# A change to a kernel

A Trainium2 kernel in raw Bass. Each change is traced through the code before it is run; then its result is given, and at the end why.

## The inputs

From the reference program:

~~~python
kernel_name = 'mk_xattn_ffn_d2_seqx_r8_64a6a6'
~~~

The reference program's inputs, by name, type and shape:

~~~text
x: float32 [4, 512, 128]
ctx_1024: float32 [4, 32, 128]
mask_BxS2_bf1: bool [4, 32]
L0_xattn_Wq: float32 [128, 128]
L0_xattn_bq: float32 [128]
L0_xattn_Wk: float32 [128, 128]
L0_xattn_bk: float32 [128]
L0_xattn_Wv: float32 [128, 128]
L0_xattn_bv: float32 [128]
L0_xattn_Wo: float32 [128, 128]
L0_xattn_bo: float32 [128]
L0_ffn_router_w: float32 [8, 128]
L0_ffn_w1: float32 [8, 128, 512]
L0_ffn_w2: float32 [8, 512, 128]
L1_xattn_Wq: float32 [128, 128]
L1_xattn_bq: float32 [128]
L1_xattn_Wk: float32 [128, 128]
L1_xattn_bk: float32 [128]
L1_xattn_Wv: float32 [128, 128]
L1_xattn_bv: float32 [128]
L1_xattn_Wo: float32 [128, 128]
L1_xattn_bo: float32 [128]
L1_ffn_router_w: float32 [128, 8]
L1_ffn_router_b: float32 [8]
L1_ffn_w1: float32 [8, 128, 1024]
L1_ffn_b1: float32 [8, 1024]
L1_ffn_w2: float32 [8, 512, 128]
L1_ffn_b2: float32 [8, 128]
~~~

## The kernel

This version passes the check below. Parts that the changes do not touch are left out, as marked.

~~~python
from contextlib import ExitStack
import numpy as np
import concourse.bass as bass
from concourse import mybir
from concourse.alu_op_type import AluOpType as ALU
ACT = mybir.ActivationFunctionType
F32 = mybir.dt.float32
F16 = mybir.dt.float16
BF16 = mybir.dt.bfloat16
I32 = mybir.dt.int32
U8 = mybir.dt.uint8
AX = mybir.AxisListType.X
P = 128
BATCH, SEQ, DIM = 4, 512, 128
KEYS, HEADS = 32, 16
HD = DIM // HEADS
TOKENS = BATCH * SEQ
TILES = TOKENS // P
GROUP = SEQ // P
GROUPS = TILES // GROUP
GW = GROUP * P
EXPERTS = 8
HID = 512
CH = HID // P
HK = HEADS * KEYS
HPC = P // KEYS
VW = HPC * (HD + 1)
BLOCK = 4
EPS = 1e-5
SCALE = float(HD) ** -0.5
FILL = -1e8 / SCALE
TOPK = (2, 1)
HOTS_ACT = (8, 4)
HOTS_CHUNK = 4
CONSTS = 21
SLOT_TILES = tuple(k * TILES + EXPERTS - 1 for k in TOPK)
MAXT = max(SLOT_TILES)
FBLOCK = 2 * BLOCK
RING = (2 * BLOCK, BLOCK)
MAXI = -(-MAXT // FBLOCK) * FBLOCK + BLOCK
DMA = 16
CREDIT = BLOCK
def ready(eng, sem, count):
    eng.wait_ge(sem, count + CREDIT)
def free(eng, sem, count):
    eng.wait_ge(sem, count + CREDIT)
def settle(eng, sem):
    eng.sem_inc(sem, 1)
def pipelined(eng, n, stages, block=BLOCK, head=None, tail=None):
    most = max(lag for lag, _ in stages)
    lead = -(-most // block)
    def steps(b, count):
        for s in range(count):
            for lag, emit in stages:
                item = b * block + (s - lag)
                if isinstance(item, int) and not 0 <= item < n:
                    continue
                emit(item, (s - lag) % block, b + (s - lag) // block)
            if head and isinstance(b, int) and b == 0:
                head(s)
            if tail and isinstance(b, int) and b * block + s >= n:
                tail(b * block + s - n)
    for b in range(lead):
        steps(b, block)
    full = n // block
    with eng.Fori(lead, full) as b:
        steps(b, block)
    steps(full, n - full * block + most)
def landed_in_ring(L, u, g):
    return g * (FBLOCK // RING[L]) + u // RING[L] + 1
def hot_order(L):
    return [*range(HOTS_ACT[L], TOPK[L] * TILES), *range(HOTS_ACT[L])]
def positive(eng, sem, count):
    if count > 0:
        eng.wait_ge(sem, count)
def build(nc, a, out):
    ctx = ExitStack()
    with ctx:
        def sb(name, shape, dt=F32):
            return ctx.enter_context(nc.sbuf_tensor(name, shape, dt))
        def sem(name):
            return ctx.enter_context(nc.semaphore(name))
        def cols(t, i, w=P):
            return t[:, bass.ds(i * w, w)]
        xn_dram = nc.dram_tensor("xn_rows", [TOKENS, DIM], F32, kind="Internal").ap()
        xx_dram = nc.dram_tensor("xn_x_rows", [TOKENS, 2 * DIM], F32, kind="Internal").ap()
        y_dram = nc.dram_tensor("expert_rows", [2 * TOKENS, DIM], F32, kind="Internal").ap()
        out_rows = out.rearrange("b s d -> (b s) d")
        x = sb("x", [P, TILES * DIM])
        ident = sb("ident", [P, P])
        headmask = sb("headmask", [P, HEADS])
        groupmask = sb("groupmask", [P, HPC])
        before = sb("before", [P, P], F16)
        ones16 = sb("ones16", [P, P], F16)
        onesb = sb("onesb", [P, P], BF16)
        iota_row = sb("iota_row", [P, P], F16)
        iota_tiles = sb("iota_tiles", [P, MAXT], F16)
        tile_no = sb("tile_no", [P, MAXT])
        prefer = sb("prefer", [P, EXPERTS])
        steps128 = sb("steps128", [P, TILES])
        token1 = sb("token1", [P, 2 * TILES])
        carry = sb("carry", [P, EXPERTS * TILES])
        ones8 = sb("ones8", [P, EXPERTS])
        eps = sb("eps", [P, 1])
        minus_half = sb("minus_half", [P, 1])
        minus_one = sb("minus_one", [P, 1])
        table_use = sb("table_use", [P, 1])
        ctx_sb = sb("ctx_sb", [P, DIM])
        ctxT = sb("ctxT", [P, P])
        ybuf = sb("ybuf", [P, 2 * 2 * GW])
        wload, ctxrep, vrows = (ybuf[:, k * GW:(k + 1) * GW] for k in range(3))
        wq, wk, wv, wo, kT = [], [], [], [], []
        bq, bk, bv, bo, kbd, vaug = [], [], [], [], [], []
        for L in range(2):
            wq.append(sb(f"wq{L}", [P, DIM]))
            wk.append(sb(f"wk{L}", [P, DIM]))
            wv.append(sb(f"wv{L}", [P, DIM]))
            wo.append(sb(f"wo{L}", [P, DIM]))
            kT.append(sb(f"kT{L}", [P, P]))
            bq.append(sb(f"bq{L}", [P, 1]))
            bk.append(sb(f"bk{L}", [P, 1]))
            bv.append(sb(f"bv{L}", [P, DIM]))
            bo.append(sb(f"bo{L}", [P, DIM]))
            kbd.append(sb(f"kbd{L}", [P, BATCH * HK]))
            vaug.append(sb(f"vaug{L}", [P, BATCH * CH * VW]))
        mask8 = sb("mask8", [P, P], U8)
        maskf = sb("maskf", [P, P])
        maskrow = sb("maskrow", [1, BATCH * HK], BF16)
        rw_in = sb("rw_in", [EXPERTS, DIM])
        rw = [sb("rw0", [P, EXPERTS]), sb("rw1", [P, EXPERTS])]
        rb = sb("rb", [P, EXPERTS])
        WC = (HID, 2 * HID + 2 * CH)
        w1 = [sb("w1_0", [P, EXPERTS * WC[0]]), sb("w1_1", [P, EXPERTS * WC[1]])]
        w_ring = sb("w_ring", [P, 2 * WC[1]])
        w2 = [sb("w2_0", [P, EXPERTS * HID]), sb("w2_1", [P, EXPERTS * HID])]
        b1_in = sb("b1_in", [EXPERTS * 2 * CH, P])
        b2 = sb("b2", [P, EXPERTS * DIM])
        bst = sb("bst", [P, TILES * 6])
        mv = sb("mv", [P, TILES * 2])
        bst2 = sb("bst2", [P, GROUP * 6])
        mv2 = sb("mv2", [P, GROUP * 2])
        vareps, rstd, minus_mean, nbias = (sb(n, [P, TILES]) for n in ("vareps", "rstd", "minus_mean", "nbias"))
        vareps2, rstd2, mr2, nbias2 = (sb(n, [P, TILES]) for n in ("vareps2", "rstd2", "mr2", "nbias2"))
        xn = sb("xn", [P, 2 * GW])
        xT = sb("xT", [P, TOKENS])
        xb = sb("xb", [P, BLOCK * DIM])
        qT = sb("qT", [P, 2 * P])
        mx = sb("mx", [P, 2 * HEADS])
        shifted = sb("shifted", [P, 2 * HK])
        probs = sb("probs", [P, 2 * HK])
        probsT = sb("probsT", [P, 2 * HK])
        rsum = sb("rsum", [P, 2 * HEADS])
        heads_out = sb("heads_out", [P, 2 * DIM])
        headsT = sb("headsT", [P, 2 * P])
        TE = TILES * EXPERTS
        lg = sb("lg", [P, TE])
        gexp = sb("gexp", [P, TILES])
        red = sb("red", [P, 8, TILES])
        tmp = sb("tmp", [P, TE])
        tmp2 = sb("tmp2", [P, TE])
        oh = [sb("oh0", [P, TE]), sb("oh1", [P, TE])]
        oh16 = sb("oh16", [P, TE], F16)
        tot = sb("tot", [P, TE])
        incl = sb("incl", [P, TE])
        slotmat = sb("slotmat", [P, TE])
        cmp = sb("cmp", [P, EXPERTS * TILES])
        etile = sb("etile", [P, 4, EXPERTS])
        cmpj = sb("cmpj", [P, MAXT * EXPERTS])
        etabf = sb("etabf", [P, MAXT])
        etab = [sb("etab0", [P, MAXT], I32), sb("etab1", [P, MAXT], I32)]
        gate = [sb("gate0", [P, TILES]), sb("gate1", [P, TILES])]
        slotf = sb("slotf", [P, 2 * TILES])
        slot = [sb("slots_0", [P, 2 * TILES], I32), sb("slots_1", [P, 2 * TILES], I32)]
        slot_r = sb("slot_r", [P, 2 * TILES], I32)
        slot_j = sb("slot_j", [P, 2 * TILES], I32)
        rowf = sb("rowf", [P, 2 * TILES])
        rowhot = xT[:, :].bitcast(F16)
        away = sb("away", [P, 2 * P])
        colhot = sb("colhot", [P, 2 * TILES * MAXT], F16)
        tabf = sb("tabf", [P, 3 * MAXT])
        gidx = [sb("gidx0", [P, MAXI], I32), sb("gidx1", [P, MAXI], I32)]
        sidx = [sb("sidx0", [P, MAXI], I32), sb("sidx1", [P, MAXI], I32)]
        idx_ring = sb("idx_ring", [P, 2 * BLOCK], I32)
        idx2_ring = sb("idx2_ring", [P, 2 * BLOCK], I32)
        rows = sb("rows", [P, BLOCK * 2 * DIM])
        slotsT = sb("slotsT", [P, 2 * P])
        sig, hidT = shifted, probsT
        xkeep = sb("xkeep", [P, BLOCK * DIM])
        yout = xb
        psA = ctx.enter_context(nc.psum_tensor("psA", [P, 4 * 512], F32))
        psB = ctx.enter_context(nc.psum_tensor("psB", [P, 2 * 512], F32))
        psX = ctx.enter_context(nc.psum_tensor("psX", [P, 512], F32))
        psL = ctx.enter_context(nc.psum_tensor("psL", [P, 512], F32))
        def b1_column(r, c):
            return w_ring[:, r * WC[1] + 2 * HID + c:r * WC[1] + 2 * HID + c + 1]
        def ps_scores(r):
            return psA[:, r * 512:r * 512 + HK]
        def ps_logits(g):
            return psX if g == GROUPS - 1 else psL
        def ps_probsT(r):
            return psA[:, (2 + r) * 512:(2 + r) * 512 + HK]
        ps_out = psB[:, 0:CH * VW]
        ps_oT, ps_y = psB[:, 512:512 + P], psB[:, 512 + P:512 + P + DIM]
        ps_slots, ps_rows = [psX[:, 0:P], psL[:, 0:P]], [psB[:, 0:DIM], psB[:, 512:512 + DIM]]
        ps_q = psX[:, 0:P]
        ps_group = [[psA[:, 0:512]] + [psL[:, :]] * (GROUPS - 1), [psA[:, 0:512], psA[:, 512:2 * 512]] * 2]
        setup_banks = [psA[:, k * 512:k * 512 + P] for k in range(4)] + [psB[:, 0:P], psB[:, 512:512 + P],
                                                                         psX[:, 0:P], psL[:, 0:P]]
        in_x = [sem(f"in_x{g}") for g in range(GROUPS)]
        in_ctx, in_wk, in_wv, in_w0, in_w1, in_b0, in_bo, in_small, in_router = map(sem, (
            "in_ctx", "in_wk", "in_wv", "in_w0", "in_w1", "in_b0", "in_bo", "in_small", "in_router"))
        in_e0, in_e1, in_bias = map(sem, ("in_e0", "in_e1", "in_bias"))
        consts, zeroed, ident_ready = sem("consts"), sem("zeroed"), sem("ident_ready")
        ps_set, sb_set = sem("ps_set"), sem("sb_set")
        gates_ready, terms = sem("gates_ready"), sem("terms")
        rw_ps, rw_ready = sem("rw_ps"), sem("rw_ready")
        kT_ready, keys_ready, rep_ready = sem("kT_ready"), sem("keys_ready"), sem("rep_ready")
        mask_ready, kbd_ready = sem("mask_ready"), [sem("kbd0_ready"), sem("kbd1_ready")]
        vaug_ready = [sem("vaug0_ready"), sem("vaug1_ready")]
        mrow_ready = sem("mrow_ready")
        vchain = sem("vchain")
        stat, mv_ready, pchain = sem("stat"), sem("mv_ready"), sem("pchain")
        nb_ready, xT_ps, xT_ready = sem("nb_ready"), sem("xT_ps"), sem("xT_ready")
        xn_ready = [sem("xn_ready_act"), sem("xn_ready_dve")]
        logit, x_mixed, x_half = sem("logit"), sem("x_mixed"), sem("x_half")
        y_in, y_scaled = [sem("y_in0"), sem("y_in1")], sem("y_scaled")
        stored, stored_x = [sem("stored0"), sem("stored1")], sem("stored_x")
        names = ["q_ps", "qT", "s_ps", "mx", "sh", "p", "pT_ps", "pT", "o_ps", "rs", "o", "oT_ps", "oT", "y_ps",
                 "x1", "xb", "stat2", "mv2", "veps2", "rstd2", "mr2", "nb2"]
        A = {n: sem(n) for n in names}
        landed = sem("landed")
        fnames = ["idx", "idx2", "keep", "w", "T_ps", "xT", "h_ps", "act", "hid", "y_ps", "y"]
        F = [{n: sem(f"f_{n}_{L}") for n in fnames} for L in range(2)]
        gathered = [[sem(f"gathered{L}_{u}") for u in range(RING[L])] for L in range(2)]
        written = [[sem(f"written{L}_{u}") for u in range(BLOCK)] for L in range(2)]
        R = [{n: sem(f"r_{n}_{L}") for n in ("gap", "exp", "onehot", "prefix", "hots", "table", "experts",
                                     "slots", "away", "hots_act", "columns", "tokens")}
             for L in range(2)]
        waited = {n: sem(f"waited_{n}") for n in ("gpsimd", "vector")}
# ... lines 240 to 243 left out
            "vector": ("mx", "sh", "rs", "o", "x1", "stat2", "mv2"),
        }
        expert_makers = {
            "gpsimd": ((), ()), "tensor": (("T_ps", "h_ps", "y_ps"),) * 2,
            "scalar": (("xT", "hid", "y"), ("xT", "act")), "vector": (("idx", "idx2", "w"), ("idx", "idx2", "w", "keep", "hid", "y")),
        }
        def give_credit(eng, name):
            for n in makers[name]:
                eng.sem_inc(A[n], CREDIT)
            for L in range(2):
                for n in expert_makers[name][L]:
                    eng.sem_inc(F[L][n], CREDIT)
        def row(ap):
            return ap.rearrange("(a n) -> a n", a=1).partition_broadcast(P).rearrange("p a n -> p (a n)")
        def column(ap):
            return ap.rearrange("(p a) -> p a", a=1)
        block = ctx.enter_context(nc.Block())
        @block.sync
        def _(sp):
            sp.sem_inc(landed, CREDIT)
            xr = a["x"].rearrange("b (t p) d -> p (b t) d", p=P)
            xv = x[:, :].rearrange("p (t d) -> p t d", d=DIM)
            sp.dma_start(ctx_sb[:, :], a["ctx_1024"].rearrange("b s d -> (b s) d")).then_inc(in_ctx, 16)
            sp.dma_start(xv[:, 0:GROUP, :], xr[:, 0:GROUP, :]).then_inc(in_x[0], 16)
            sp.dma_start(wk[0][:, :], a["L0_xattn_Wk"]).then_inc(in_wk, 16)
            sp.dma_start(wv[0][:, :], a["L0_xattn_Wv"]).then_inc(in_wv, 16)
            for g in range(1, GROUPS):
                sp.dma_start(xv[:, g * GROUP:(g + 1) * GROUP, :], xr[:, g * GROUP:(g + 1) * GROUP, :]).then_inc(in_x[g], 16)
            sp.dma_start(wq[0][:, :], a["L0_xattn_Wq"]).then_inc(in_w0, 16)
            sp.dma_start(wo[0][:, :], a["L0_xattn_Wo"]).then_inc(in_w0, 16)
            sp.dma_start(bo[0][:, :], row(a["L0_xattn_bo"])).then_inc(in_bo, 16)
            sp.dma_start(mask8[:, :], row(a["mask_BxS2_bf1"].rearrange("b k -> (b k)"))).then_inc(in_small, 16)
            sp.dma_start(rw_in[:, :], a["L0_ffn_router_w"]).then_inc(in_router, 16)
            sp.dma_start(rw[1][:, :], a["L1_ffn_router_w"]).then_inc(in_router, 16)
            sp.dma_start(rb[:, :], row(a["L1_ffn_router_b"])).then_inc(in_router, 16)
            for k, n in enumerate(("Wq", "Wk", "Wv", "Wo")):
                sp.dma_start(wload[:, k * DIM:(k + 1) * DIM], a[f"L1_xattn_{n}"]).then_inc(in_w1, 16)
            sp.dma_start(bk[1][:, :], column(a["L1_xattn_bk"])).then_inc(in_small, 16)
            sp.dma_start(bv[1][:, :], row(a["L1_xattn_bv"])).then_inc(in_small, 16)
            sp.dma_start(bq[1][:, :], column(a["L1_xattn_bq"])).then_inc(in_small, 16)
            sp.dma_start(bo[1][:, :], row(a["L1_xattn_bo"])).then_inc(in_small, 16)
            sp.dma_start(b2[:, :], row(a["L1_ffn_b2"].rearrange("e d -> (e d)"))).then_inc(in_bias, 16)
            sp.dma_start(b1_in[:, :], a["L1_ffn_b1"].rearrange("e (c p) -> (e c) p", p=P)).then_inc(in_bias, 16)
            for L, s_in in ((0, in_e0), (1, in_e1)):
                n1 = HID * (L + 1)
                sp.dma_start(w1[L][:, :].rearrange("p (e n) -> p e n", n=WC[L])[:, :, 0:n1],
                             a[f"L{L}_ffn_w1"].rearrange("e c n -> c e n")).then_inc(s_in, 16)
                sp.dma_start(w2[L][:, :].rearrange("p (k d) -> p k d", d=DIM),
                             a[f"L{L}_ffn_w2"].rearrange("e (c p) d -> p (e c) d", p=P)).then_inc(s_in, 16)
            y_rows = y_dram.rearrange("(k g t p) d -> p k g t d", p=P, t=GROUP, g=GROUPS)
            for L in range(2):
                if L == 1:
                    sp.wait_ge(vaug_ready[1], 2 * BATCH)
                    for g in range(GROUPS):
                        positive(sp, x_mixed, GROUP * (g - 1))
                        for k in range(2):
                            sp.dma_start(ybuf[:, ((g % 2) * 2 + k) * GW:((g % 2) * 2 + k + 1) * GW]
                                         .rearrange("p (t d) -> p t d", d=DIM), y_rows[:, k, g]).then_inc(y_in[g % 2], 16)
                dst = xn_dram if L == 0 else xx_dram[:, 0:DIM]
                for g in range(GROUPS):
                    if L == 1:
                        ready(sp, A["x1"], TILES + GROUP * (g + 1))
                        sp.dma_start(xx_dram[g * GW:(g + 1) * GW, DIM:].rearrange("(t p) d -> p t d", p=P),
                                     xv[:, g * GROUP:(g + 1) * GROUP, :]).then_inc(stored_x, 16)
                    for h in range(2):
                        sp.wait_ge(xn_ready[h], (TILES * (2 * L + 1) + GROUP * (g + 1)) // 2)
                    sp.dma_start(dst[g * GW:(g + 1) * GW, :].rearrange("(t p) d -> p t d", p=P),
                                 xn[:, (g % 2) * GW:(g % 2 + 1) * GW].rearrange("p (t d) -> p t d", d=DIM)
                                 ).then_inc(stored[g % 2], 16)
                def landed_rows(j, u, g):
                    sp.wait_ge(written[L][u], 16 * (g + 1))
                    sp.sem_inc(landed, 1)
                pipelined(sp, SLOT_TILES[L], [(0, landed_rows)])
        @block.gpsimd
        def _(pool):
            give_credit(pool, "gpsimd")
            pool.memset(ident[:, :], 0.0).then_inc(zeroed, 1)
            pool.wait_ge(zeroed, 1)
            pool.affine_select(out=ident[:, :], in_=ident[:, :], compare_op=ALU.not_equal, fill=1.0, base=0,
                               pattern=[[-1, P]], channel_multiplier=1).then_inc(ident_ready, 1)
            pool.memset(headmask[:, :], 1.0).then_inc(zeroed, 1)
            pool.memset(groupmask[:, :], 1.0).then_inc(zeroed, 1)
            pool.memset(before[:, :], 1.0).then_inc(zeroed, 1)
            pool.memset(carry[:, :], 1.0).then_inc(zeroed, 1)
            pool.memset(ones16[:, :], 1.0).then_inc(consts, 1)
            pool.memset(onesb[:, :], 1.0).then_inc(consts, 1)
            pool.memset(ones8[:, :], 1.0).then_inc(consts, 1)
            pool.memset(minus_half[:, :], -0.5).then_inc(consts, 1)
            pool.memset(eps[:, :], EPS).then_inc(consts, 1)
            pool.memset(minus_one[:, :], -1.0).then_inc(consts, 1)
            for t in (*gidx, *sidx):
                pool.memset(t[:, :], 0).then_inc(consts, 1)
            pool.wait_ge(zeroed, 5)
            for m, n, w in ((headmask, HEADS, HD), (groupmask, HPC, KEYS)):
                pool.affine_select(out=m[:, :], in_=m[:, :], compare_op=ALU.is_ge, fill=0.0, base=0,
                                   pattern=[[-w, n]], channel_multiplier=1).then_inc(zeroed, 1)
            pool.wait_ge(zeroed, 7)
            for m, n, w in ((headmask, HEADS, HD), (groupmask, HPC, KEYS)):
                pool.affine_select(out=m[:, :], in_=m[:, :], compare_op=ALU.is_ge, fill=0.0, base=w - 1,
                                   pattern=[[w, n]], channel_multiplier=-1).then_inc(consts, 1)
            pool.affine_select(out=before[:, :], in_=before[:, :], compare_op=ALU.is_gt, fill=0.0, base=0,
                               pattern=[[1, P]], channel_multiplier=-1).then_inc(consts, 1)
            pool.affine_select(out=carry[:, :], in_=carry[:, :], compare_op=ALU.not_equal, fill=0.0, base=0,
                               pattern=[[0, EXPERTS], [1, TILES]], channel_multiplier=0).then_inc(consts, 1)
            for t, pat, base, cm in (
                    (iota_row, [[1, P]], 0, 0), (iota_tiles, [[1, MAXT]], 0, 0), (tile_no, [[1, MAXT]], 0, 0),
                    (prefer, [[-1, EXPERTS]], EXPERTS, 0), (steps128, [[P, TILES]], 0, 0),
                    (token1[:, 0:TILES], [[P, TILES]], 1, 1), (token1[:, TILES:], [[-P, TILES]], -1, -1)):
                pool.iota(t[:, :], pat, base=base, channel_multiplier=cm,
                          allow_small_or_imprecise_dtypes=True).then_inc(consts, 1)
            def spread_keys(L):
                for b in range(BATCH // 2, BATCH):
                    pool.tensor_tensor(kbd[L][:, b * HK:(b + 1) * HK].rearrange("p (h k) -> p h k", h=HEADS),
                                       kT[L][:, b * KEYS:(b + 1) * KEYS].unsqueeze(1).to_broadcast([P, HEADS, KEYS]),
                                       headmask[:, :].unsqueeze(2).to_broadcast([P, HEADS, KEYS]),
                                       ALU.mult).then_inc(kbd_ready[L], 1)
            links = [0]
            def link(ins):
                links[0] += 1
                ins.then_inc(pchain, 1)
                pool.wait_ge(pchain, links[0])
            for L in range(2):
                D, N0 = A, L * TILES
                def norm_terms(g):
                    c = slice(g * GROUP, (g + 1) * GROUP)
                    pool.wait_ge(terms, 2 * (L * GROUPS + g + 1))
                    link(pool.tensor_tensor(rstd[:, c], vareps[:, c], minus_half[:, :].to_broadcast([P, GROUP]), ALU.pow))
                    pool.tensor_tensor(nbias[:, c], minus_mean[:, c], rstd[:, c], ALU.mult).then_inc(nb_ready, 1)
                def residual(i, u, g):
                    free(pool, D["x1"], N0 + i + 1 - BLOCK)
                    pool.tensor_tensor(xb[:, u * DIM:(u + 1) * DIM], cols(x, i), bo[L][:, :], ALU.add
                                       ).then_inc(D["xb"], 1)
                def norm_terms2(i, u, g):
                    if u != GROUP - 1:
                        return
                    G0 = L * GROUPS
                    c = bass.ds(g * GROUP, GROUP)
                    m = mv2[:, :].rearrange("p (t k) -> p k t", k=2)
                    ready(pool, D["mv2"], N0 + i + 1)
                    pool.tensor_tensor(vareps2[:, c], m[:, 1, :], eps[:, :].to_broadcast([P, GROUP]), ALU.add
                                       ).then_inc(D["veps2"], 1)
                    ready(pool, D["veps2"], G0 + g + 1)
                    pool.tensor_tensor(rstd2[:, c], vareps2[:, c], minus_half[:, :].to_broadcast([P, GROUP]), ALU.pow
                                       ).then_inc(D["rstd2"], 1)
                    ready(pool, D["rstd2"], G0 + g + 1)
                    pool.tensor_tensor(mr2[:, c], m[:, 0, :], rstd2[:, c], ALU.mult).then_inc(D["mr2"], 1)
                    ready(pool, D["mr2"], G0 + g + 1)
                    pool.tensor_tensor(nbias2[:, c], mr2[:, c], minus_one[:, :].to_broadcast([P, GROUP]), ALU.mult
                                       ).then_inc(D["nb2"], 1)
                for g in range(GROUPS):
                    norm_terms(g)
                    if g == 0:
                        pool.wait_ge(kT_ready, L + 1)
                        spread_keys(L)
                pool.wait_ge(mv_ready, N0 + TILES)
                if L == 0:
                    pool.wait_ge(in_bo, 16)
                pipelined(pool, TILES, [(1, residual), (4, norm_terms2)])
                if L == 0:
                    pool.wait_ge(in_small, 16 * 5)
                    pool.tensor_copy(maskf[:, :], mask8[:, :]).then_inc(mask_ready, 1)
                    pool.wait_ge(mask_ready, 1)
                    pool.tensor_scalar(maskrow[0:1, :].rearrange("p (b h k) -> p b h k", b=BATCH, h=HEADS),
                                       maskf[0:1, :].rearrange("p (b k) -> p b k", b=BATCH).unsqueeze(2)
                                       .to_broadcast([1, BATCH, HEADS, KEYS]),
                                       -1.0, -FILL, ALU.add, ALU.mult).then_inc(mrow_ready, 1)
                NT = SLOT_TILES[L]
                pool.wait_ge(R[L]["columns"], 1)
                for c in hot_order(L)[::HOTS_CHUNK]:
                    col3 = colhot[:, c * NT:(c + HOTS_CHUNK) * NT].rearrange("p (q j) -> p q j", j=NT)
                    pool.tensor_tensor(col3, col3, token1[:, c:c + HOTS_CHUNK].unsqueeze(2)
                                       .to_broadcast([P, HOTS_CHUNK, NT]), ALU.mult).then_inc(R[L]["tokens"], 1)
                for u in range(2):
                    pool.wait_ge(stored[u], 16 * 2 * (L + 1))
                if L == 1:
                    pool.wait_ge(stored_x, 16 * GROUPS)
                W = (L + 1) * DIM
                src = xn_dram if L == 0 else xx_dram
                def gather(j, u, g):
                    v = u % RING[L]
                    if not (isinstance(j, int) and j < RING[L]):
                        free(pool, F[L]["T_ps"], j + 1 - RING[L])
                        if L == 1:
                            free(pool, F[L]["keep"], j + 1 - RING[L])
                    ready(pool, F[L]["idx"], 2 * g + u // BLOCK + 1)
                    settle(pool, waited["gpsimd"])
                    pool.indirect_dma_start(rows[:, v * W:(v + 1) * W], None, src,
                                            bass.IndirectOffsetOnAxis(ap=idx_ring[:, u:u + 1], axis=0)
                                            ).then_inc(gathered[L][v], 16)
                dst, rows_out = (y_dram, 2 * TOKENS) if L == 0 else (out_rows, TOKENS)
                last_row = pool.to_reg(rows_out - 1)
                def scatter(j, u, g):
                    v = u % BLOCK
                    ready(pool, F[L]["y"], j + 1)
                    ready(pool, F[L]["idx2"], 2 * g + u // BLOCK + 1)
                    settle(pool, waited["gpsimd"])
                    pool.indirect_dma_start(dst, bass.IndirectOffsetOnAxis(ap=idx2_ring[:, u:u + 1], axis=0),
                                            yout[:, v * DIM:(v + 1) * DIM], None,
                                            bounds_check=last_row, oob_is_err=False
                                            ).then_inc(written[L][v], 16)
                LAG = (7, 6)[L]
                pipelined(pool, NT, [(0, gather), (LAG, scatter)], block=FBLOCK)
        @block.scalar
        def _(act):
            act.dma_start(bk[0][:, :], column(a["L0_xattn_bk"])).then_inc(in_b0, 16)
            act.dma_start(bv[0][:, :], row(a["L0_xattn_bv"])).then_inc(in_b0, 16)
            act.dma_start(bq[0][:, :], column(a["L0_xattn_bq"])).then_inc(in_b0, 16)
            give_credit(act, "scalar")
            def load_table(function):
                act.activation(table_use[:, :], eps[:, :], function)
            act.wait_ge(consts, CONSTS)
            load_table(ACT.Exp)
            for L in range(2):
                D, N0 = A, L * TILES
                def normalise(n, rs, nb):
                    def emit(g):
                        if n % 2 == 0:
                            act.wait_ge(nb_ready, L * GROUPS + g + 1)
                        else:
                            ready(act, D["nb2"], L * GROUPS + g + 1)
                        positive(act, xT_ps, GROUPS * n + g - 1)
                        if g >= 2 and n % 2:
                            act.wait_ge(stored[g % 2], 16 * (2 * L + g // 2))
                        for t in range(GROUP // 2):
                            i = g * GROUP + t
                            act.activation(xn[:, ((g % 2) * GROUP + t) * P:((g % 2) * GROUP + t + 1) * P],
                                           x[:, i * DIM:(i + 1) * DIM], ACT.Identity, bias=nb[:, i:i + 1],
                                           scale=rs[:, i:i + 1]).then_inc(xn_ready[0], 1)
                    return emit
                def evac_x(n):
                    def emit(g):
                        act.wait_ge(xT_ps, GROUPS * n + g + 1)
                        act.activation(xT[:, g * GW:(g + 1) * GW], ps_group[n % 2][g], ACT.Copy).then_inc(xT_ready, 1)
                    return emit
                def evac_q(i, u, g):
                    r = u % 2
                    ready(act, D["q_ps"], N0 + i + 1)
                    free(act, D["s_ps"], N0 + i - 1)
                    act.activation(qT[:, r * P:(r + 1) * P], ps_q, ACT.Identity, bias=bq[L][:, 0:1]).then_inc(D["qT"], 1)
                def exp(i, u, g):
                    r = u % 2
                    ready(act, D["sh"], N0 + i + 1)
                    free(act, D["pT_ps"], N0 + i - 1)
                    act.activation(probs[:, r * HK:(r + 1) * HK], shifted[:, r * HK:(r + 1) * HK], ACT.Exp,
                                   scale=SCALE).then_inc(D["p"], 1)
                def evac_p(i, u, g):
                    r = u % 2
                    ready(act, D["pT_ps"], N0 + i + 1)
                    free(act, D["o_ps"], N0 + i - 1)
                    act.activation(probsT[:, r * HK:(r + 1) * HK], ps_probsT(r), ACT.Copy
                                   ).then_inc(D["pT"], 1)
                def evac_o(i, u, g):
                    r = u % 2
                    ready(act, D["oT_ps"], N0 + i + 1)
                    free(act, D["y_ps"], N0 + i - 1)
                    act.activation(headsT[:, r * P:(r + 1) * P], ps_oT, ACT.Copy).then_inc(D["oT"], 1)
                if L == 1:
                    load_table(ACT.Exp)
                norm1, evac1 = normalise(2 * L, rstd, nbias), evac_x(2 * L)
                def scale_rows(g):
                    if L == 0:
                        return
                    act.wait_ge(gates_ready, 1)
                    act.wait_ge(y_in[g % 2], 32 * (g // 2 + 1))
                    for t in range(GROUP):
                        at = ((g % 2) * 2 * GROUP + t) * DIM
                        i = g * GROUP + t
                        last = act.activation(ybuf[:, at:at + DIM], ybuf[:, at:at + DIM], ACT.Copy, scale=gate[0][:, i:i + 1])
                    last.then_inc(y_scaled, 1)
                scale_rows(1)
                norm1(0)
                evac1(0)
                scale_rows(2)
                norm1(1)
                def normalise_next(k):
                    if k + 1 < GROUPS:
                        evac1(k + 1)
                    if k == 0:
                        scale_rows(3)
                    if k + 2 < GROUPS:
                        norm1(k + 2)
                if L == 0:
                    act.wait_ge(in_b0, 16 * 3)
                norm, evac = normalise(2 * L + 1, rstd2, nbias2), evac_x(2 * L + 1)
                rest = [[(norm, 0), (norm, 1)], [(evac, 0), (norm, 2)], [(evac, 1)], [(evac, 2), (norm, 3)]]
                def normalise_rest(k):
                    for stage, g in rest[k]:
                        stage(g)
                pipelined(act, TILES, [(4, evac_o), (0, evac_q), (2, evac_p), (1, exp)],
                          head=normalise_next, tail=normalise_rest)
                evac(GROUPS - 1)
                act.wait_ge(R[L]["slots"], 1)
                for q in range(HOTS_ACT[L]):
                    act.activation(away[:, q % 2 * P:(q % 2 + 1) * P], iota_row[:, :], ACT.Abs, scale=-1.0,
                                   bias=rowf[:, q:q + 1]).then_inc(R[L]["away"], 1)
                    act.wait_ge(R[L]["away"], q + 1)
                    act.activation(rowhot[:, q * P:(q + 1) * P], away[:, q % 2 * P:(q % 2 + 1) * P], ACT.Relu,
                                   scale=-1.0, bias=ones8[:, 0:1]).then_inc(R[L]["hots_act"], 1)
                if L == 0:
                    act.wait_ge(R[L]["gap"], 1)
                    act.activation(gexp[:, :], red[:, 2, :], ACT.Exp).then_inc(R[L]["exp"], 1)
                load_table((ACT.Gelu, ACT.Sigmoid)[L])
                NT = SLOT_TILES[L]
                E = F[L]
                def gelu(j, u, g):
                    r = u % 2
                    ready(act, E["h_ps"], j + 1)
                    free(act, E["y_ps"], j - 1)
                    act.activation(hidT[:, r * HID:(r + 1) * HID], psA[:, r * 512:r * 512 + HID], ACT.Gelu
                                   ).then_inc(E["hid"], 1)
                def sigmoid(j, u, g):
                    r = u % 2
                    ready(act, E["h_ps"], j + 1)
                    free(act, E["hid"], j - 1)
                    for c in range(CH):
                        last = act.activation(sig[:, r * HID + c * P:r * HID + (c + 1) * P],
                                              psA[:, (2 * r + 1) * 512 + c * P:(2 * r + 1) * 512 + (c + 1) * P],
                                              ACT.Sigmoid, bias=b1_column(r, CH + c))
                    last.then_inc(E["act"], 1)
                def evac_slots(j, u, g):
                    r = u % 2
                    ready(act, E["T_ps"], j + 1)
                    free(act, E["h_ps"], j - 1)
                    act.activation(slotsT[:, r * P:(r + 1) * P], ps_slots[r], ACT.Copy).then_inc(E["xT"], 1)
                def evac_y(j, u, g):
                    ready(act, E["y_ps"], j + 1)
                    free(act, landed, j + 1 - BLOCK)
                    act.activation(yout[:, u % BLOCK * DIM:(u % BLOCK + 1) * DIM], ps_rows[u % 2], ACT.Copy
                                   ).then_inc(E["y"], 1)
                if L == 0:
                    pipelined(act, NT, [(0, evac_slots), (1, gelu), (2, evac_y)], block=FBLOCK)
                else:
                    pipelined(act, NT, [(0, evac_slots), (1, sigmoid)], block=FBLOCK)
        @block.vector
        def _(dve):
            give_credit(dve, "vector")
            links = [0]
            def chain(ins):
                links[0] += 1
                ins.then_inc(vchain, 1)
            def link(ins=None):
                if ins is not None:
                    chain(ins)
                dve.wait_ge(vchain, links[0])
            V = nc.vector
            evac = [0]
            def setup_evac(make):
                bank = setup_banks[evac[0] % 8]
                evac[0] += 1
                dve.wait_ge(ps_set, evac[0])
                make(bank).then_inc(sb_set, 1)
            def setup_keys(L):
                setup_evac(lambda ps: V.tensor_scalar(kT[L][:, :], ps, bk[L][:, 0:1], None, ALU.add))
                dve.wait_ge(sb_set, evac[0])
                if L == 1:
                    dve.wait_ge(mask_ready, 1)
                    link(V.tensor_tensor(kT[1][:, :], kT[1][:, :], maskf[:, :], ALU.mult))
                dve.sem_inc(kT_ready, 1)
                def spread_keys():
                    for b in range(BATCH // 2):
                        V.tensor_tensor(kbd[L][:, b * HK:(b + 1) * HK].rearrange("p (h k) -> p h k", h=HEADS),
                                        kT[L][:, b * KEYS:(b + 1) * KEYS].unsqueeze(1).to_broadcast([P, HEADS, KEYS]),
                                        headmask[:, :].unsqueeze(2).to_broadcast([P, HEADS, KEYS]),
                                        ALU.mult).then_inc(*((kbd_ready[L], 1) if b else (keys_ready, 1)))
                if L == 0:
                    spread_keys()
                return spread_keys
            def setup_values(L, spread_keys):
                for b in range(BATCH):
                    setup_evac(lambda ps: V.tensor_tensor(vrows[:, b * DIM:(b + 1) * DIM], ps, bv[L][:, :], ALU.add))
                dve.wait_ge(sb_set, evac[0])
                va = vaug[L][:, :].rearrange("p (b h d) -> p b h d", b=BATCH, h=HEADS)
                for b in range(BATCH):
                    vc = va[:, b].rearrange("p (c h) d -> p c h d", c=CH)
                    vr = vrows[:, b * DIM:(b + 1) * DIM].rearrange("p (c h d) -> p c h d", c=CH, h=HPC)
                    V.tensor_tensor(vc[:, :, :, 0:HD], vr,
                                    groupmask[:, :].unsqueeze(1).unsqueeze(3).to_broadcast([P, CH, HPC, HD]),
                                    ALU.mult).then_inc(vaug_ready[L], 1)
                    V.tensor_copy(vc[:, :, :, HD], groupmask[:, :].unsqueeze(1).to_broadcast([P, CH, HPC])
                                  ).then_inc(vaug_ready[L], 1)
                if L == 1:
                    spread_keys()
            def setup_layer1():
                dve.wait_ge(in_small, 16 * 5)
                for k, t in enumerate((wq, wk, wv, wo)):
                    setup_evac(lambda ps: V.tensor_copy(t[1][:, :], ps))
                setup_values(1, setup_keys(1))
                setup_evac(lambda ps: V.tensor_copy(
                    w1[1][:, :].rearrange("p (e n) -> p e n", n=WC[1])[:, :, 2 * HID:],
                    ps[:, 0:EXPERTS * 2 * CH].rearrange("p (e c) -> p e c", e=EXPERTS)))
                dve.wait_ge(sb_set, evac[0])
            def mix(L, g):
                tiles = range(g * GROUP, (g + 1) * GROUP)
                if L == 1:
                    dve.wait_ge(y_in[g % 2], 32 * (g // 2 + 1))
                    def rows(k, t):
                        at = (((g % 2) * 2 + k) * GROUP + t) * DIM
                        return ybuf[:, at:at + DIM]
                    for k in range(2) if g == 0 else (1,):
                        for t, i in enumerate(tiles):
                            xi = x[:, i * DIM:(i + 1) * DIM]
# ... lines 645 to 670 left out
            def normalise_half(n, rs, nb):
                def emit(g):
                    L = n // 2
# ... lines 674 to 695 left out
            for L in range(2):
# ... lines 697 to 711 left out
                def stats_next(k):
                    if k + 2 < GROUPS:
                        mix(L, k + 2)
                    if k + 1 < GROUPS:
                        half(k + 1)
                    elif L == 0:
                        dve.wait_ge(rw_ps, 1)
                        V.tensor_copy(rw[0][:, :], psL[:, 0:EXPERTS]).then_inc(rw_ready, 1)
                    if k + 2 < GROUPS:
                        stats(L, k + 2)
                def highest(i, u, g):
                    r = u % 2
                    ready(dve, D["s_ps"], N0 + i + 1)
                    V.tensor_reduce(mx[:, r * HEADS:(r + 1) * HEADS], ps_scores(r).rearrange("p (h k) -> p h k", h=HEADS),
                                    axis=AX, op=ALU.max).then_inc(D["mx"], 1)
                def shift(i, u, g):
                    r = u % 2
                    ready(dve, D["mx"], N0 + i + 1)
                    free(dve, D["p"], N0 + i - 1)
                    V.tensor_tensor(shifted[:, r * HK:(r + 1) * HK].rearrange("p (h k) -> p h k", h=HEADS),
                                    ps_scores(r).rearrange("p (h k) -> p h k", h=HEADS),
                                    mx[:, r * HEADS:(r + 1) * HEADS].unsqueeze(2).to_broadcast([P, HEADS, KEYS]),
                                    ALU.subtract).then_inc(D["sh"], 1)
                def invert(i, u, g):
                    r = u % 2
                    ready(dve, D["o_ps"], N0 + i + 1)
                    V.reciprocal(rsum[:, r * HEADS:(r + 1) * HEADS], ps_out.rearrange("p (h d) -> p h d", h=HEADS)[:, :, HD]
                                 ).then_inc(D["rs"], 1)
                def normalise(i, u, g):
                    r = u % 2
                    ready(dve, D["rs"], N0 + i + 1)
                    free(dve, D["oT_ps"], N0 + i - 1)
                    V.tensor_tensor(heads_out[:, r * DIM:(r + 1) * DIM].rearrange("p (h d) -> p h d", h=HEADS),
                                    ps_out.rearrange("p (h d) -> p h d", h=HEADS)[:, :, 0:HD],
                                    rsum[:, r * HEADS:(r + 1) * HEADS].unsqueeze(2).to_broadcast([P, HEADS, HD]),
                                    ALU.mult).then_inc(D["o"], 1)
                def add(i, u, g):
                    ready(dve, D["y_ps"], N0 + i + 1)
                    ready(dve, D["xb"], N0 + i + 1)
                    V.tensor_tensor(cols(x, i), ps_y, xb[:, u * DIM:(u + 1) * DIM], ALU.add).then_inc(D["x1"], 1)
                def row_stats(i, u, g):
                    ready(dve, D["x1"], N0 + i + 1)
                    if u == 0:
                        free(dve, D["mr2"], L * GROUPS + g)
                    settle(dve, waited["vector"])
                    V.bn_stats(bst2[:, 6 * u:6 * u + 6], cols(x, i)).then_inc(D["stat2"], 1)
                def aggregate(i, u, g):
                    ready(dve, D["stat2"], N0 + i + 1)
                    settle(dve, waited["vector"])
                    V.bn_aggr(mv2[:, 2 * u:2 * u + 2], bst2[:, 6 * u:6 * u + 6]).then_inc(D["mv2"], 1)
                half2 = normalise_half(2 * L + 1, rstd2, nbias2)
                rest = [[0, 1], [2], [], [], [3]]
                def normalise_rest(k):
                    for g in rest[k]:
                        half2(g)
# ... lines 767 to 769 left out
                K = TOPK[L]
                NT = SLOT_TILES[L]
                def te(t):
                    return t.rearrange("p (t e) -> p t e", e=EXPERTS)
                def et(t):
                    return t.rearrange("p (e t) -> p e t", t=TILES)
                def fetch_gather(j, half):
                    V.tensor_copy(idx_ring[:, half * BLOCK:(half + 1) * BLOCK], gidx[L][:, bass.ds(j, BLOCK)]
                                  ).then_inc(F[L]["idx"], 1)
                SUM, RM = red[:, 0, :], red[:, 1, :]
# ... lines 780 to 831 left out
                KT = K * TILES
# ... lines 833 to 840 left out
                dve.wait_ge(R[L]["slots"], 1)
                for q in range(HOTS_ACT[L], KT):
                    V.tensor_scalar(rowhot[:, q * P:(q + 1) * P], iota_row[:, :], rowf[:, q:q + 1], None,
                                    ALU.is_equal).then_inc(R[L]["hots"], 1)
# ... lines 845 to 871 left out
                E = F[L]
                def fetch_indices(j, u, g):
                    if u % BLOCK or (isinstance(j, int) and j + BLOCK >= NT):
                        return
                    if isinstance(j, int) and j == 0:
                        return
                    free(dve, F[L]["T_ps"], j)
                    settle(dve, waited["vector"])
                    fetch_gather(j + BLOCK, (u // BLOCK + 1) % 2)
                def fetch_scatter(j, u, g):
                    if u % BLOCK:
                        return
                    if L == 1 or not (isinstance(j, int) and j == 0):
                        free(dve, landed, (0, SLOT_TILES[0])[L] + j - BLOCK)
                    settle(dve, waited["vector"])
                    V.tensor_copy(idx2_ring[:, u:u + BLOCK], sidx[L][:, bass.ds(j, BLOCK)]).then_inc(F[L]["idx2"], 1)
# ... lines 888 to 903 left out
                def glu(j, u, g):
                    r = u % 2
                    ready(dve, E["act"], j + 1)
                    free(dve, E["y_ps"], j - 1)
                    for c in range(CH):
                        w = slice(r * HID + c * P, r * HID + (c + 1) * P)
                        last = V.scalar_tensor_tensor(hidT[:, w], psA[:, 2 * r * 512 + c * P:2 * r * 512 + (c + 1) * P],
                                                      b1_column(r, c), sig[:, w], ALU.add, ALU.mult)
                    last.then_inc(E["hid"], 1)
                def residual(j, u, g):
                    ready(dve, E["y_ps"], j + 1)
                    ready(dve, E["keep"], j + 1)
                    free(dve, landed, SLOT_TILES[0] + j + 1 - BLOCK)
                    v = u % BLOCK
                    V.tensor_tensor(yout[:, v * DIM:(v + 1) * DIM], ps_rows[u % 2],
                                    xkeep[:, v * DIM:(v + 1) * DIM], ALU.add).then_inc(E["y"], 1)
# ... lines 920 to 927 left out
        def _(pe):
            give_credit(pe, "tensor")
            T = nc.tensor
            done = [0]
            def setup(emit):
                n = done[0]
                if n > 7:
                    pe.wait_ge(sb_set, n - 7)
                emit(setup_banks[n % 8]).then_inc(ps_set, 1)
                done[0] += 1
            def setup_keys_values(L):
                if L == 0:
                    pe.wait_ge(in_wk, 16)
                    pe.wait_ge(sb_set, 1)
                setup(lambda d: T.matmul(d, wk[L][:, :], ctxT[:, :], start=True, stop=True))
                if L == 0:
                    pe.wait_ge(in_wv, 16)
                    pe.wait_ge(rep_ready, 1)
                for b in range(BATCH):
                    setup(lambda d: T.matmul(d, ctxrep[:, b * P:(b + 1) * P], wv[L][:, :], start=True, stop=True))
            def setup_layer1():
                ready(pe, F[0]["y"], SLOT_TILES[0])
                pe.wait_ge(in_w1, 16 * 4)
                for k in range(4):
                    setup(lambda d: T.transpose(d, wload[:, k * DIM:(k + 1) * DIM], ident[:, :]))
                pe.wait_ge(sb_set, done[0])
                setup_keys_values(1)
                pe.wait_ge(in_bias, 32)
                setup(lambda d: T.transpose(d[:, 0:EXPERTS * 2 * CH], b1_in[:, :],
                                            ident[0:EXPERTS * 2 * CH, 0:EXPERTS * 2 * CH]))
                pe.wait_ge(sb_set, done[0])
# ... lines 959 to 962 left out
            for L in range(2):
                D, N0 = A, L * TILES
                def transpose_x(n):
                    def emit(g):
                        before_it = g - 1 if n % 2 else g
                        positive(pe, xT_ready, GROUPS * n + before_it)
                        for t in range(GROUP):
                            pe.wait_ge(xn_ready[t // 2], (TILES * n + GROUP * g) // 2 + t % 2 + 1)
                            last = T.transpose(ps_group[n % 2][g][:, t * P:(t + 1) * P],
                                               xn[:, ((g % 2) * GROUP + t) * P:((g % 2) * GROUP + t + 1) * P],
                                               ident[:, :])
                        last.then_inc(xT_ps, 1)
                    return emit
                def logits(g):
                    pe.wait_ge(rw_ready, 1)
                    pe.wait_ge(xT_ready, GROUPS * (2 * L + 1) + g + 1)
                    for i in range(g * GROUP, (g + 1) * GROUP):
                        T.matmul(ps_logits(g)[:, i * EXPERTS:(i + 1) * EXPERTS], xT[:, i * P:(i + 1) * P], rw[L][:, :],
                                 start=True, stop=True).then_inc(logit, 1)
                def queries(i, u, g):
                    free(pe, D["qT"], N0 + i)
                    T.matmul(ps_q, wq[L][:, :], cols(xT, i), start=True, stop=True).then_inc(D["q_ps"], 1)
                def scores(i, u, g):
                    r = u % 2
                    if isinstance(i, int) and i == 0:
                        pe.wait_ge(keys_ready, L + 1)
                    ready(pe, D["qT"], N0 + i + 1)
                    free(pe, D["sh"], N0 + i - 1)
                    last = T.matmul(ps_scores(r), qT[:, r * P:(r + 1) * P], cols(kbd[L], g, HK), start=True, stop=L == 0)
                    if L == 1:
                        last = T.matmul(ps_scores(r), onesb[0:1, :], cols(maskrow, g, HK), start=False, stop=True)
                    last.then_inc(D["s_ps"], 1)
                def transpose_p(i, u, g):
                    r = u % 2
                    ready(pe, D["p"], N0 + i + 1)
                    free(pe, D["pT"], N0 + i - 1)
                    for c in range(CH):
                        last = T.transpose(ps_probsT(r)[:, c * P:(c + 1) * P],
                                           probs[:, r * HK + c * P:r * HK + (c + 1) * P], ident[:, :])
                    last.then_inc(D["pT_ps"], 1)
                def values(i, u, g):
                    r = u % 2
                    ready(pe, D["pT"], N0 + i + 1)
                    free(pe, D["o"], N0 + i)
                    if isinstance(i, int) and i == 0:
                        pe.wait_ge(vaug_ready[L], 2 * BATCH)
                    for c in range(CH):
                        last = T.matmul(ps_out[:, c * VW:(c + 1) * VW],
                                        probsT[:, r * HK + c * P:r * HK + (c + 1) * P],
                                        vaug[L][:, bass.ds(g * CH * VW + c * VW, VW)], start=True, stop=True)
                    last.then_inc(D["o_ps"], 1)
                def transpose_o(i, u, g):
                    r = u % 2
                    ready(pe, D["o"], N0 + i + 1)
                    free(pe, D["x1"], N0 + i)
                    T.transpose(ps_oT, heads_out[:, r * DIM:(r + 1) * DIM], ident[:, :]).then_inc(D["oT_ps"], 1)
                def project(i, u, g):
                    r = u % 2
                    ready(pe, D["oT"], N0 + i + 1)
                    T.matmul(ps_y, headsT[:, r * P:(r + 1) * P], wo[L][:, :], start=True, stop=True).then_inc(D["y_ps"], 1)
# ... lines 1023 to 1032 left out
                def transpose_next(k):
                    if k + 1 < GROUPS:
                        first(k + 1)
                    else:
                        pe.wait_ge(xT_ready, GROUPS * (2 * L + 1))
                        pe.wait_ge(kbd_ready[L], BATCH - 1)
                        if L == 0:
                            pe.wait_ge(in_router, 16 * 3)
                            T.transpose(psL[:, 0:EXPERTS], rw_in[:, :], ident[0:EXPERTS, 0:EXPERTS]).then_inc(rw_ps, 1)
                rest = [[], [(transpose, 0)], [(transpose, 1), (logits, 0)], [(transpose, 2), (logits, 1)]]
                def transpose_rest(k):
                    if k == 1:
                        ready(pe, D["sh"], N0 + TILES)
                    for stage, g in rest[k]:
                        stage(g)
# ... lines 1048 to 1052 left out
                NT = SLOT_TILES[L]
# ... lines 1054 to 1057 left out
                KT = TOPK[L] * TILES
                for n, q in enumerate(hot_order(L)):
                    pe.wait_ge(R[L]["tokens"], n // HOTS_CHUNK + 1)
                    if q >= HOTS_ACT[L]:
                        pe.wait_ge(R[L]["hots"], n + 1)
                    else:
# ... lines 1064 to 1067 left out
                E = F[L]
                pe.wait_ge(R[L]["experts"], 1)
                pe.wait_ge((in_e0, in_e1)[L], 32)
                W = (L + 1) * DIM
                def transpose_rows(j, u, g):
                    r = u % 2
                    v = u % RING[L]
                    pe.wait_ge(gathered[L][v], 16 * landed_in_ring(L, u, g))
                    free(pe, E["xT"], j - 1)
                    T.transpose(ps_slots[r], rows[:, v * W:v * W + DIM], ident[:, :]).then_inc(E["T_ps"], 1)
                def up(j, u, g):
                    r = u % 2
                    ready(pe, E["xT"], j + 1)
                    ready(pe, E["w"], j + 1)
                    free(pe, E["hid"], j - 1)
                    for c in range((L + 1) * CH):
                        at = ((L + 1) * r + c // CH) * 512 + c % CH * P
                        last = T.matmul(psA[:, at:at + P], w_ring[:, r * WC[1] + c * P:r * WC[1] + (c + 1) * P],
                                        slotsT[:, r * P:(r + 1) * P], start=True, stop=True)
                    last.then_inc(E["h_ps"], 1)
                def down(j, u, g):
                    r = u % 2
                    e = pe.value_load(etab[L][0:1, bass.ds(j, 1)], min_val=0, max_val=EXPERTS - 1)
                    ready(pe, E["hid"], j + 1)
                    free(pe, E["y"], j - 1)
                    for c in range(CH):
                        last = T.matmul(ps_rows[r], hidT[:, r * HID + c * P:r * HID + (c + 1) * P],
                                        w2[L][:, bass.ds(e * HID + c * DIM, DIM)], start=c == 0, stop=c == CH - 1)
                    last.then_inc(E["y_ps"], 1)
                pipelined(pe, NT, [(0, transpose_rows), (1, up), (2, down)], block=FBLOCK)
_INS = ['x', 'ctx_1024', 'mask_BxS2_bf1'] + [
# ... lines 1099 to 1101 left out
def kernel(**inputs):
# ... lines 1103 to 1106 left out
    for name in _INS:
# ... lines 1108 to 1111 left out
        aps[name] = nc.dram_tensor(f"in_{name}", v.shape, mybir.dt.from_np(v.dtype), kind="ExternalInput").ap()
    out = nc.dram_tensor("out", (BATCH, SEQ, DIM), F32, kind="ExternalOutput").ap()
# ... lines 1114 to 1117 left out
~~~

## The check

Each version is built for the chip and then run in the instruction-level simulator with its race detector on. The run must end, and the outputs must be finite and agree with the reference within bounds. A version can fail by a data race, a semaphore race, a deadlock, NaN or inf, wrong values, a read of memory that it has not written, or a refusal by the build. The simulator fills memory that was never written with NaN and refuses most reads of bytes that still belong to an earlier tile.

## Change 1, to the kernel above

~~~diff
--- before.py
+++ after.py
@@ -30,7 +30,7 @@
 SCALE = float(HD) ** -0.5
 FILL = -1e8 / SCALE
 TOPK = (2, 1)
-HOTS_ACT = (8, 4)
+HOTS_ACT = (8, 5)
 HOTS_CHUNK = 4
 CONSTS = 21
 SLOT_TILES = tuple(k * TILES + EXPERTS - 1 for k in TOPK)
~~~

### Trace

1. The diff has one hunk. `HOTS_ACT` goes from (8, 4) to (8, 5), so only layer 1 changes. It feeds `hot_order(1)`, the Act loop over `away`/`rowhot`, the DVE loop `range(HOTS_ACT[L], KT)`, the Pool chunks over `colhot` and `token1`, and the PE order with the `hots`, `hots_act` and `tokens` waits.

2. Sizes for layer 1: TOPK is 1 and TILES is 16, so KT = 16. `SLOT_TILES[1]` = 16 + 7 = 23, so NT = 23. `SLOT_TILES[0]` = 39 = MAXT. `colhot` has 2·16·39 = 1248 columns.

3. Act loop: q runs 0..4. `away[:, q % 2 * P:...]` takes halves 0, 1, 0, 1, 0. The wait on `R[L]["away"]` reaches q + 1 = 1..5, against five increments from the same loop. The fifth `rowhot` piece is 512:640, inside the F16 view of `xT`. The function operands are unchanged. Nothing starves here.

4. DVE loop: q runs 5..15, giving 11 increments of `hots`. PE walks `hot_order(1)` = 5,6,...,15,0,1,2,3,4. For q = 5..15, n is 0..10 and the wait is n + 1 = 1..11. The eleventh is met by the DVE's eleventh. The Act-side wait in the `else` is left out. The printed half agrees in count.

5. Does the Pool's chunking still cover every column? The code is `for c in hot_order(L)[::HOTS_CHUNK]`, which takes the entry at 0, 4, 8, 12 and then multiplies `c .. c + 3` as consecutive columns. Before the change the order was 4..15,0..3, so c = 4, 8, 12, 0: columns 4-7, 8-11, 12-15, 0-3, all sixteen once.

6. After the change entry 0 is 5, entry 4 is 9, entry 8 is 13 and entry 12 is 1 (entries 11..15 are 0,1,2,3,4). The chunks are 5-8, 9-12, 13-16 and 1-4. Column 0 is in no chunk. Column 16 is in one, though layer 1 has only 0..15.

7. Is column 16 out of bounds? The slice for c = 13 is `colhot[:, 299:391]`, inside 1248. `token1[:, 13:17]` is inside its 32 columns and reaches the first negative column, written by the `iota`. Columns 368:391 of `colhot` lie in the area of layer 0, whose width is 32·39, and layer 0's Pool chunks write all of it. PE in layer 1 visits no q = 16, so the extra product is unused.

8. Count of `tokens`: four increments. PE waits n // 4 + 1: n = 0..3 need 1 for q = 5..8; n = 4..7 need 2 for q = 9..12; n = 8..10 need 3 for q = 13..15; n = 11 (q = 0) needs 3; n = 12..15 (q = 1..4) need 4. Each multiplied column is finished when PE may read it. For q = 0 no Pool instruction writes it, and `pool.wait_ge(R[L]["columns"], 1)` precedes the third increment. No hang or race appears in these steps.

9. What does column 0 hold, then? The Pool multiplies in place (`col3, col3, token1...`), turning the column one-hot into token number plus one. Lines that build `colhot` are left out, but the in-place product needs ones there. Unmultiplied, tile 0 contributes 1 for each of its 128 tokens where it should give 1..128 (`token1[:, 0:TILES]` with base 1, channel multiplier 1, pattern step P).

10. Consequence: all 128 tokens of tile 0 decode as token 0. `gidx[1]` gathers row 0 for them, and `sidx[1]` scatters them to row 0 of `out_rows`. The decoding lines are left out, but no printed source gives the token within a tile other than `token1`. Layer 1 writes `out` only through `scatter`, so rows 1..127 of `out` get no write.

11. Do duplicate writes of row 0 matter earlier? Several slot tiles may hold such tokens, and scatters j and j + 1 are not waited on between issues; the Trainium skill's DMA page says DMAs through the same engine are not ordered and that repeated scatter indices keep one writer. A data race report is possible if the detector resolves indirect rows. The written values are all results for token 0, perhaps through different experts, so they are finite.

12. The space total does not move and no new instruction form appears. The simulator fills unwritten memory with NaN, so 127 unwritten output rows should come back as NaN.

13. Ranking: the lost multiplication of column 0 is certain on every schedule. Its visible form is most likely non-finite rows in `out`; finite wrong values follow if the output buffer starts with finite contents, and a race on row 0 is the other possibility. The forecast is a failure, by NaN in the output.

Verdict before the run: it produces NaN or inf (chance of passing: 3 in 100).

### Result

The version failed with a data race.

~~~text
RaceCondition: Single-core race (core 0)
WRITE(out) without proper synchronization with prior op WRITE(out) that updates written1_0 to 16, but this WRITE only waited on written1_0 >= 0. Both are SDMA packets (numbered per (queue, engine) ring, over the whole run, in the order their producers registered them): prior is packets on SWDGE queue 0 (qPoolDynamic) engines 0,1,2,3,4 (#85 on engine 0); current is packets on SWDGE queue 0 (qPoolDynamic) engines 0,1,2,3,4,5 (#89 on engine 0): the two DMAs spray these bytes over their engines differently (or the simulator does not know which engine moves which byte of one of them, as for a DMA t [cut]
Prior Instruction I-776 :  PL DMACopy out=[dt.float32@out_set:[[128, 2048], [1, 128]]] in=[dt.float32@xb_set:[[512, 128], [1, 128]], dt.int32@idx2_ring_set:[[8, 128], [1, 1]], R[Pool_val_2047_730]] queue=qPoolDynamic mode=Copy oob_is_err=False cce_op=AluOpType.bypass single_packet=False ant_dge_precooked=False  update:S[written1_0]+=16
Current Instruction I-803 :  PL DMACopy out=[dt.float32@out_set:[[128, 2048], [1, 128]]] in=[dt.float32@xb_set+256:[[512, 128], [1, 128]], dt.int32@idx2_ring_set+2:[[8, 128], [1, 1]], R[Pool_val_2047_730]] queue=qPoolDynamic mode=Copy oob_is_err=False cce_op=AluOpType.bypass single_packet=False ant_dge_precooked=False  update:S[written1_2]+=16
~~~

## Trying a fix

Steps 6 and 10 found this fault, and step 11 this symptom: I-776 (`written1_0`) and I-803 (`written1_2`) both write `out`; the wait was only `written1_0` >= 0. Repair: Pool chunks must start at multiples of `HOTS_CHUNK`, and PE's `tokens` wait must follow each q's chunk.

~~~diff
--- before.py
+++ after.py
@@ -410,5 +410,6 @@
                 NT = SLOT_TILES[L]
                 pool.wait_ge(R[L]["columns"], 1)
-                for c in hot_order(L)[::HOTS_CHUNK]:
+                lead = HOTS_ACT[L] // HOTS_CHUNK * HOTS_CHUNK
+                for c in (*range(lead, TOPK[L] * TILES, HOTS_CHUNK), *range(0, lead, HOTS_CHUNK)):
                     col3 = colhot[:, c * NT:(c + HOTS_CHUNK) * NT].rearrange("p (q j) -> p q j", j=NT)
                     pool.tensor_tensor(col3, col3, token1[:, c:c + HOTS_CHUNK].unsqueeze(2)
@@ -1058,5 +1059,5 @@
                 KT = TOPK[L] * TILES
                 for n, q in enumerate(hot_order(L)):
-                    pe.wait_ge(R[L]["tokens"], n // HOTS_CHUNK + 1)
+                    pe.wait_ge(R[L]["tokens"], (q // HOTS_CHUNK - HOTS_ACT[L] // HOTS_CHUNK) % (KT // HOTS_CHUNK) + 1)
                     if q >= HOTS_ACT[L]:
                         pe.wait_ge(R[L]["hots"], n + 1)
~~~

Layer 1's chunks become 4-7, 8-11, 12-15 and 0-3, each column once. PE waits 1 for q = 5..7, then 2, 3 and 4; q = 4 needs 1 and comes last. Layer 0 keeps its order and waits, and both totals of `tokens` stay. The main risk is the left-out `hots_act` wait or another hidden use of the split at 4. A pass is likely. Chance of passing: 88 in 100.

The patched version passed the check.

The pass bears out the cause: all sixteen columns are multiplied and the race is gone. The two edits were tested only together, and the patched version was not run on a chip. The patch cures the fault and keeps `HOTS_ACT = (8, 5)`. It gives up the match between Pool and PE order: column 4, which PE takes last, is in the first chunk. The left-out `hots_act` wait was not edited.

## Why change 1 failed

The deciding rule is from code and message: scatters with no wait between them need disjoint rows. Before the change the starts 4, 8, 12, 0 covered every column, so each token had its own row.

A chip would be harmed: tile 0's other rows of `out` get no write, and DMAs through one engine are not ordered (the Trainium skill's DMA page). The race ended the run before any value was compared. That the duplicates name row 0 is inferred from `token1`, since the lines that build `colhot` and decode the indices are left out.

The trace in hindsight. Steps 5 to 10 reached the cause. Step 13 went wrong in ranking: it put "NaN in the output" first and left the race as "the other possibility". Step 12's NaN rows can be seen only after the run ends, while the race detector stops at the later of two overlapping scatters. Step 11 asked whether the detector "resolves indirect rows" and left it open, without counting the waits.

The printed code had the count. `free(dve, landed, SLOT_TILES[0] + j + 1 - BLOCK)` holds scatter j only behind scatter j - 4, so scatters fewer than four apart are unordered and safe only while their rows differ. With the 128 tokens of tile 0 probably spread over experts and all naming row 0, an overlap among near scatters was to be expected, ahead of any output comparison.

To carry over. When a loop takes every n-th entry of a reordered list and treats the next n indices as consecutive, check that the wrap falls on a chunk boundary. If the lost work feeds scatter indices, count how many scatters may be in flight, because duplicates across them race before any output is compared.
